# A change to a kernel

A Trainium2 kernel in raw Bass. Each change is traced through the code before it is run; then its result is given, and at the end why.

## The inputs

From the reference program:

~~~python
kernel_name = 'mk_flamingo_gated_d1_seqx_r8_ab9dc0'
~~~

The reference program's inputs, by name, type and shape:

~~~text
x: float32 [64, 64, 128]
ctx_1024: float32 [64, 64, 128]
g_xattn: float32 [1]
g_ffn: float32 [1]
L0_xattn_Wq: float32 [128, 128]
L0_xattn_bq: float32 [128]
L0_xattn_Wk: float32 [128, 128]
L0_xattn_bk: float32 [128]
L0_xattn_Wv: float32 [128, 128]
L0_xattn_bv: float32 [128]
L0_xattn_Wo: float32 [128, 128]
L0_xattn_bo: float32 [128]
L0_ffn_sg: float32 [352, 128]
L0_ffn_su: float32 [352, 128]
L0_ffn_sd: float32 [128, 352]
L0_ffn_rg: float32 [7, 352, 128]
L0_ffn_ru: float32 [7, 352, 128]
L0_ffn_rd: float32 [7, 128, 352]
L0_ffn_wr: float32 [7, 128]
L0_ffn_rb: float32 [7]
~~~

## The kernel

This version passes the check below. Parts that the changes do not touch are left out, as marked.

~~~python
from contextlib import ExitStack
import concourse.bass as bass
from concourse import mybir
F32 = mybir.dt.float32
F32R = mybir.dt.float32r
BF16 = mybir.dt.bfloat16
ALU = mybir.AluOpType
ACT = mybir.ActivationFunctionType
AX = mybir.AxisListType
P = 128
D = 128
B, L = 64, 64
H, DK = 16, 8
U = L // 2
I = 352
E = 8
GB = 8
NG = B // GB
GT = GB * L
NT = GT // P
CH = [(0, 128), (128, 128), (256, 96)]
NC_ = len(CH)
NS = E * NC_
HS = 5
VW = DK + 1
SCORES_AT = {6 + 3 * (b // 2) + b % 2: b for b in range(GB)}
TRANSPOSE_AT = {n + 1: b for n, b in SCORES_AT.items()}
CONTEXT_AT = {9 + 3 * m: m for m in range(NT)}
NORMALISE_AT = {n + 1: m for n, m in CONTEXT_AT.items()}
PROJECT_AT = {n + 2: m for n, m in CONTEXT_AT.items()}
QEXP_AT = {n - 3: b for n, b in SCORES_AT.items()}
BIG = 1e30
EPS = 1e-5
SCALE = float(DK) ** -0.5
def gated_block(nc, x, ctxT, gates, wq, bq, wk, bk, wv, bv, wo, bo, wgu, wd, wrT, rb, out):
    st = ExitStack()
    with st:
        def sb(name, shape, dt=F32):
            return st.enter_context(nc.sbuf_tensor(name, shape, dt))
        def sem(name):
            return st.enter_context(nc.semaphore(name))
        bank = [st.enter_context(nc.psum_tensor(f"bank{i}", [P, 512], F32)) for i in range(8)]
        ident = sb("ident", [P, P])
        quadpick = sb("quadpick", [P, GB, 4, L], BF16)
        picked = sb("picked", [P, GB, 4])
        quadmask = sb("quadmask", [P, 4])
        headsum = sb("headsum", [P, GB, P])
        rowmask = sb("rowmask", [P, 4])
        halfmask = sb("halfmask", [P, 2])
        pick16 = sb("pick16", [16, E, P], F32R)
# ... lines 51 to 53 left out
        bqk = sb("bqk", [P, 2])
# ... lines 55 to 63 left out
        GUW = E * 2 * I
        gu_hi = sb("gu_hi", [P, GUW], F32R)
        gu_lo = sb("gu_lo", [P, GUW], F32R)
        wd_hi = sb("wd_hi", [P, NC_, E * D], F32R)
        wd_lo = sb("wd_lo", [P, NC_, E * D], F32R)
# ... lines 69 to 83 left out
        qsq = xnT
# ... lines 85 to 89 left out
        bias = sb("bias", [P, L])
        seld = sb("seld", [P, 2, L])
        selP = sb("selP", [P, NT, H])
        vblk = sb("vblk", [P, GB * 8, 2, VW])
        mx = sb("mx", [P, 2, 8])
        prob = sb("prob", [P, 2, 8, L])
        pick16f = prob[0:16].rearrange("p s a k -> p (s a k)").rearrange("p (e n) -> p e n", e=E)
        probT = sb("probT", [P, 2, 512])
        vtmp = probT[:, 0].rearrange("p (b d) -> p b d", b=4)
# ... lines 99 to 105 left out
        lg = sb("lg", [P, NT, 7])
        lt = sb("lt", [P, NT, 7])
        oh1 = sb("oh1", [P, NT, 7])
        oh2 = sb("oh2", [P, NT, 7])
        rs = sb("rs", [P, 8, NT])
        W = sb("W", [P, NT, 8])
        W16 = sb("W16", [P, NT, 16])
        whi = sb("whi", [P, NT, 8], F32R)
        WT = sb("WT", [16, GT], F32R)
        work = sb("work", [P, 7168])
        wB = work[:, 0:1024].rearrange("p (s t) -> p s t", s=2)
        acc = work[:, 1024:1536]
        yw = work[:, 1536:2048]
        fin = work[:, 2048:2560].rearrange("p (m d) -> p m d", m=NT)
        x2keep = work[:, 2560:3072].rearrange("p (m d) -> p m d", m=NT)
        tg = work[:, 4096:5120].rearrange("p (s t) -> p s t", s=2)
        ag = work[:, 5120:6144].rearrange("p (s t) -> p s t", s=2)
        hg = work[:, 6144:7168].rearrange("p (s t) -> p s t", s=2)
        h_hi = sb("h_hi", [P, HS, GT], F32R)
        h_lo = sb("h_lo", [P, HS, GT], F32R)
        small_in = sem("small_in")
        wqkv_in = sem("wqkv_in")
        wgt_a_in = sem("wgt_a_in")
        wgt_b_in = sem("wgt_b_in")
        wgt_c_in = sem("wgt_c_in")
        wgt_c2_in = sem("wgt_c2_in")
        c_ident = sem("c_ident")
        c_gp = sem("c_gp")
        c_masks = sem("c_masks")
        c_zero = sem("c_zero")
        c_pick = sem("c_pick")
        rowmask_ok = sem("rowmask_ok")
        pick_ok = sem("pick_ok")
        tgate_ok = sem("tgate_ok")
        tbo_ok = sem("tbo_ok")
        wr_ok = sem("wr_ok")
        wgt_hi = sem("wgt_hi")
        wgt_lo = sem("wgt_lo")
        wgt_c_hi = sem("wgt_c_hi")
        wgt_c_lo = sem("wgt_c_lo")
        x_in = sem("x_in")
        ctx_in = sem("ctx_in")
        out_done = sem("out_done")
# ... lines 149 to 160 left out
        qsq_ok = sem("qsq_ok")
# ... lines 162 to 170 left out
        vtmp_ok = sem("vtmp_ok")
        vblk_ok = sem("vblk_ok")
# ... lines 173 to 195 left out
        lg_ok = sem("lg_ok")
        rt_ok = sem("rt_ok")
        dif_ok = sem("dif_ok")
        edif_ok = sem("edif_ok")
        w_ok = sem("w_ok")
# ... lines 201 to 211 left out
        lo_ok = sem("lo_ok")
# ... lines 213 to 218 left out
        arrived = sem("arrived")
# ... lines 220 to 223 left out
        def meet(eng):
            eng.drain().then_inc(arrived, 1)
            eng.wait_ge(go[eng.engine], 1)
            eng.sem_inc(go[eng.engine], -1)
        def meet_pool(gp):
            gp.drain()
            gp.wait_ge(arrived, 4)
            gp.sem_inc(arrived, -4)
            gp.sem_clear(counted)
            for sem_ in go.values():
                gp.sem_inc(sem_, 1)
        x_v = x.rearrange("(t p) d -> p t d", p=P)
        out_v = out.rearrange("(t p) d -> p t d", p=P)
        @block.sync
        def _(sp):
# ... lines 239 to 261 left out
            for dst, src in ((bqk[:, 0:1], bq.unsqueeze(1)), (bqk[:, 1:2], bk.unsqueeze(1)),
# ... lines 263 to 265 left out
                             (rb_b[:], rb.unsqueeze(0).broadcast_to([P, 7])),
                             (gate_in[:], gates.unsqueeze(0).broadcast_to([P, 2]))):
                sp.dma_start(dst, src).then_inc(small_in, 16)
            half = GUW // 2
            sp.dma_start(work[:, 0:half], wgu[:, 0:half]).then_inc(wgt_a_in, 16)
            sp.dma_start(work[:, half:GUW], wgu[:, half:GUW]).then_inc(wgt_b_in, 16)
            sp.dma_start(work[0:96, GUW:GUW + E * D].rearrange("p (e h) -> p e h", e=E),
                         wd[:, 256:352, :].rearrange("e i h -> i e h")).then_inc(wgt_c2_in, 16)
            next_group(1)
            sp.wait_ge(wgt_hi, 1)
            sp.wait_ge(wgt_lo, 1)
            for c in range(2):
                sp.dma_start(work[:, c * E * D:(c + 1) * E * D].rearrange("p (e h) -> p e h", e=E),
                             wd[:, c * P:(c + 1) * P, :].rearrange("e i h -> i e h")).then_inc(wgt_c_in, 16)
            sp.wait_ge(x_in, 32)
            sp.wait_ge(ctx_in, 64)
            meet(sp)
# ... lines 283 to 299 left out
        def _(gp):
# ... lines 301 to 317 left out
            gp.affine_select(out=pick16f, in_=pick16f, compare_op=ALU.not_equal, fill=1.0, base=-E,
                             pattern=[[-1, E], [0, P]], channel_multiplier=1).then_inc(c_pick, 1)
            def expand_queries(b):
                gp.tensor_tensor(
                    qexp[:, b], q[:, b * L:(b + 1) * L].unsqueeze(1).broadcast_to([P, 4, L]),
                    rowmask[:].unsqueeze(2).broadcast_to([P, 4, L]), ALU.mult).then_inc(qexp_ok, 1)
            def spread_values(hv):
                gp.wait_ge(vtmp_ok, hv + 1)
                for px in range(2):
                    src = vtmp.rearrange("p b (j x c d) -> p (b j) x c d", j=4, x=2, c=2)[:, :, px]
                    dst = vblk[:, hv * 32:hv * 32 + 32, px, 0:DK].rearrange("p (n c) d -> p n c d", c=2)
                    gp.tensor_scalar(dst, src, halfmask[:, px:px + 1], None, ALU.mult).then_inc(vblk_ok, 1)
            def attend(n):
                if n == 0:
                    gp.wait_ge(var_ok, 1)
                    gp.tensor_tensor(rstd[:], ve[:], negh[:], ALU.pow).then_inc(rstd_ok, 1)
                if n == 1:
                    gp.wait_ge(tbo_ok, 1)
                    gp.tensor_tensor(xpb[:], xg[:], tbo[:].unsqueeze(1).broadcast_to([P, NT, D]),
                                     ALU.add).then_inc(xpb_ok, 1)
                if n == 2:
                    gp.wait_ge(q_ok, 1)
                    gp.tensor_tensor(qsq[:], q[:], q[:], ALU.mult).then_inc(qsq_ok, 1)
                    gp.wait_ge(rowmask_ok, 1)
                    gp.wait_ge(c_zero, 8)
                if n in QEXP_AT:
                    expand_queries(QEXP_AT[n])
                if n == 5:
                    spread_values(0)
                if n == 7:
                    spread_values(1)
                if n == 21:
                    gp.wait_ge(var2_ok, 1)
                    gp.tensor_tensor(rstd2[:], ve2[:], negh[:], ALU.pow).then_inc(rstd2_ok, 1)
            def weights_lo():
                half = GUW // 2
                for k in range(2):
                    gp.wait_ge(wgt_hi, k + 1)
                    gp.tensor_tensor(gu_lo[:, k * half:(k + 1) * half], work[:, k * half:(k + 1) * half],
                                     gu_hi[:, k * half:(k + 1) * half].bitcast(F32),
                                     ALU.subtract).then_inc(wgt_lo, 1)
                gp.wait_ge(wgt_c_hi, 1)
                gp.tensor_tensor(wd_lo[0:96, 2], work[0:96, GUW:GUW + E * D], wd_hi[0:96, 2].bitcast(F32),
                                 ALU.subtract).then_inc(wgt_c_lo, 1)
                for c in range(2):
                    gp.wait_ge(wgt_c_hi, c + 2)
                    gp.tensor_tensor(wd_lo[:, c], work[:, c * E * D:(c + 1) * E * D],
                                     wd_hi[:, c].bitcast(F32), ALU.subtract).then_inc(wgt_c_lo, 1)
            def lo_part(n):
                w = CH[n % 3][1]
                gp.wait_ge(hi_ok, n + 1)
                gp.tensor_tensor(h_lo[0:w, n % HS], hg[0:w, n % 2], h_hi[0:w, n % HS].bitcast(F32),
                                 ALU.subtract).then_inc(lo_ok, 1)
            def add_expert(e):
                gp.wait_ge(yw_ok, e + 1)
                if e == 0:
                    gp.tensor_copy(acc, yw).then_inc(acc_ok, 1)
                else:
                    gp.wait_ge(acc_ok, e)
                    gp.tensor_tensor(acc, acc, yw, ALU.add).then_inc(acc_ok, 1)
            def iteration(experts, attention):
                for n in range(NS):
                    if attention and n == 0:
                        attend(0)
                    if experts and n >= 1:
                        lo_part(n - 1)
                    if experts and n % 3 == 2 and n >= 5:
                        add_expert((n - 5) // 3)
                    if attention and n > 0:
                        attend(n)
                if experts:
                    lo_part(NS - 1)
                    add_expert(E - 1)
            iteration(False, True)
            weights_lo()
            meet_pool(gp)
            iteration(True, True)
            meet_pool(gp)
# ... lines 396 to 400 left out
        def _(act):
            act.wait_ge(small_in, 16 * 7)
            act.activation(tgate[:], gate_in[:], ACT.Tanh).then_inc(tgate_ok, 1)
            def weights_hi():
                half = GUW // 2
                for k, arrived in enumerate((wgt_a_in, wgt_b_in)):
                    act.wait_ge(arrived, 16)
                    act.copy(gu_hi[:, k * half:(k + 1) * half],
                             work[:, k * half:(k + 1) * half]).then_inc(wgt_hi, 1)
                act.wait_ge(wgt_c2_in, 16)
                act.copy(wd_hi[0:96, 2], work[0:96, GUW:GUW + E * D]).then_inc(wgt_c_hi, 1)
                act.wait_ge(wgt_c_in, 32)
                for c in range(2):
                    act.copy(wd_hi[:, c], work[:, c * E * D:(c + 1) * E * D]).then_inc(wgt_c_hi, 1)
            def probT_copy(b):
                act.wait_ge(pT_ps, b + 1)
                if b == 0:
                    act.wait_ge(vblk_ok, 4)
                if b >= 2:
                    act.wait_ge(pv_ps, b - 1)
                act.copy(probT[:, b % 2], bank[6][:]).then_inc(pT_ok, 1)
# ... lines 422 to 426 left out
            def round_h(n):
                w = CH[n % 3][1]
                act.wait_ge(h_ok, n + 1)
                if n >= HS:
                    act.wait_ge(y_ps, (n - HS) // 3 + 1)
                act.copy(h_hi[0:w, n % HS], hg[0:w, n % 2]).then_inc(hi_ok, 1)
# ... lines 433 to 438 left out
            def weight_copy(e):
                act.wait_ge(wB_ps, e + 1)
                act.copy(wB[:, e % 2], bank[4][:]).then_inc(wB_ok, 1)
            def attend(n):
                if n == 1:
                    act.wait_ge(xnT_ps, 1)
                    act.copy(xnT[:], bank[5][:]).then_inc(xnT_ok, 1)
                if n == 2:
                    act.wait_ge(q_ps, 1)
                    act.activation(q[:], bank[6][:], ACT.Identity, bias=bqk[:, 0:1]).then_inc(q_ok, 1)
                    act.wait_ge(c_zero, 1)
                    for j in range(4):
                        r = slice(32 * j, 32 * j + 32)
                        act.activation(kquad[r, j], bank[7][r, :], ACT.Identity,
                                       bias=bqk[r, 1:2]).then_inc(k_ok, 1)
            def exponentials(b):
                act.wait_ge(sub_ok, b + 1)
                act.activation(prob[:, b % 2], prob[:, b % 2], ACT.Exp, scale=SCALE).then_inc(exp_ok, 1)
            def iteration(experts, attention):
                for n in range(NS):
# ... lines 459 to 466 left out
                    if experts:
                        if n >= 1:
                            round_h(n - 1)
                        if n == 2:
                            act.wait_ge(wT_ps, 1)
                            act.copy(WT[:], bank[4][0:16, :]).then_inc(wT_ok, 1)
                        if n == 1:
                            act.wait_ge(dif_ok, 1)
                            act.activation(rs[:, 3], rs[:, 2], ACT.Exp).then_inc(edif_ok, 1)
                        if n % 3 == 0 and n >= 3:
                            weight_copy(n // 3 - 1)
                    if attention:
                        attend(n)
                if experts:
                    weight_copy(E - 1)
                    round_h(NS - 1)
                if attention:
                    act.wait_ge(xn2T_ps, 1)
                    if experts:
                        act.wait_ge(u_ps, NS)
                    act.copy(xhi[:], bank[6][:]).then_inc(xhi_ok, 1)
            iteration(False, True)
            weights_hi()
            meet(act)
            iteration(True, True)
            meet(act)
# ... lines 493 to 497 left out
        def _(dve):
# ... lines 499 to 502 left out
            dve.wait_ge(c_zero, 4)
            dve.memset(halfmask[0:64, 0:1], 1.0).then_inc(c_zero, 1)
            dve.memset(halfmask[64:128, 1:2], 1.0).then_inc(c_zero, 1)
            dve.memset(vblk[0:64, :, 0, DK:VW], 1.0).then_inc(c_zero, 1)
            dve.memset(vblk[64:128, :, 1, DK:VW], 1.0).then_inc(c_zero, 1)
            dve.wait_ge(c_ident, 1)
            dve.tensor_reduce(picked[:], ident[:].rearrange("p (b j r) -> p b r j", b=GB, j=4), AX.X,
                              ALU.add).then_inc(c_zero, 1)
            dve.tensor_reduce(quadmask[:], ident[:].rearrange("p (b j r) -> p j b r", b=GB, j=4), AX.XY,
                              ALU.add).then_inc(c_zero, 1)
            dve.wait_ge(c_zero, 10)
            dve.tensor_copy(quadpick[:], picked[:].unsqueeze(3).broadcast_to([P, GB, 4, L])).then_inc(c_zero, 1)
            dve.wait_ge(c_masks, 1)
            dve.tensor_reduce(rowmask[:], headsum[:, 0, 0:H].rearrange("p (j r) -> p r j", r=4), AX.X,
                              ALU.add).then_inc(rowmask_ok, 1)
            dve.wait_ge(c_pick, 1)
            dve.tensor_copy(pick16[:], pick16f).then_inc(pick_ok, 1)
            def first_norm():
                for m in range(NT):
                    i = dve.bn_stats(stats[:, m], xg[:, m])
                i.then_inc(bn_ok, 1)
                dve.wait_ge(bn_ok, 1)
                for m in range(NT):
                    i = dve.bn_aggr(mv[:, m], stats[:, m])
                i.then_inc(mv_ok, 1)
                dve.wait_ge(mv_ok, 1)
                dve.tensor_scalar(ve[:], mv[:, :, 1], EPS, None, ALU.add).then_inc(var_ok, 1)
                dve.wait_ge(rstd_ok, 1)
                for m in range(NT):
                    i = dve.tensor_scalar(xn[:, m], xg[:, m], mv[:, m, 0:1], rstd[:, m:m + 1],
                                          ALU.subtract, ALU.mult)
                i.then_inc(xn_ok, 1)
# ... lines 535 to 605 left out
            def second_norm():
                dve.wait_ge(rstd2_ok, 1)
                for m in range(NT):
                    i = dve.tensor_scalar(xn2[:, m], x2[:, m], mv2[:, m, 0:1], rstd2[:, m:m + 1],
                                          ALU.subtract, ALU.mult)
                i.then_inc(xn2_ok, 1)
            def take_logits():
                dve.tensor_tensor(lg[:], bank[7][:, 0:NT * 8].rearrange("p (m e) -> p m e", e=8)[:, :, 0:7],
                                  rb_b[:].unsqueeze(1).broadcast_to([P, NT, 7]), ALU.add).then_inc(lg_ok, 1)
            def top2():
                k = [0]
                def step(ins):
                    k[0] += 1
                    ins.then_inc(rt_ok, 1)
                    dve.wait_ge(rt_ok, k[0])
                b7 = lambda a: a.unsqueeze(2).broadcast_to([P, NT, 7])
                first = firstof[:].unsqueeze(1).broadcast_to([P, NT, 7])
                m1, m2, dif, edif, den, w1, w2, v = (rs[:, i] for i in range(8))
                dve.wait_ge(lg_ok, 1)
                for top, pick in ((m1, oh1), (m2, oh2)):
                    step(dve.tensor_reduce(top, lg[:], AX.X, ALU.max))
                    step(dve.tensor_tensor(lt[:], lg[:], b7(top), ALU.is_equal))
                    step(dve.tensor_tensor(lt[:], lt[:], first, ALU.mult))
                    step(dve.tensor_reduce(v, lt[:], AX.X, ALU.max))
                    step(dve.tensor_tensor(pick[:], lt[:], b7(v), ALU.is_equal))
                    if pick is oh1:
                        dve.scalar_tensor_tensor(lg[:], oh1[:], -BIG, lg[:], ALU.mult, ALU.add).then_inc(w_ok, 1)
                        dve.wait_ge(w_ok, 1)
                dve.tensor_tensor(dif, m2, m1, ALU.subtract).then_inc(dif_ok, 1)
                dve.wait_ge(edif_ok, 1)
                dve.tensor_scalar(den, edif, 1.0, 2.0, ALU.add, ALU.mult).then_inc(w_ok, 1)
                dve.wait_ge(w_ok, 2)
                dve.reciprocal(w1, den).then_inc(w_ok, 1)
                dve.wait_ge(w_ok, 3)
                dve.tensor_tensor(w2, edif, w1, ALU.mult).then_inc(w_ok, 1)
                dve.tensor_tensor(oh1[:], oh1[:], b7(w1), ALU.mult).then_inc(w_ok, 1)
                dve.wait_ge(w_ok, 5)
                dve.tensor_tensor(oh2[:], oh2[:], b7(w2), ALU.mult).then_inc(w_ok, 1)
                dve.wait_ge(w_ok, 6)
                dve.tensor_tensor(W[:, :, 1:8], oh1[:], oh2[:], ALU.add).then_inc(w_ok, 1)
                dve.wait_ge(w_ok, 7)
                dve.tensor_copy(whi[:], W[:]).then_inc(w_ok, 1)
                dve.wait_ge(w_ok, 8)
                dve.tensor_copy(W16[:, :, 0:8], whi[:].bitcast(F32))
                dve.tensor_tensor(W16[:, :, 8:16], W[:], whi[:].bitcast(F32), ALU.subtract).then_inc(var_w, 1)
            def weigh(e):
                dve.wait_ge(y_ps, e + 1)
                dve.wait_ge(wB_ok, e + 1)
                if e >= 1:
                    dve.wait_ge(acc_ok, e)
                dve.tensor_tensor(yw, bank[4][:], wB[:, e % 2], ALU.mult).then_inc(yw_ok, 1)
# ... lines 657 to 674 left out
            def attend(n):
                if n == 3:
                    choose()
                if n == 4:
                    value_bias(0)
                if n == 5:
                    query_mask()
                if n == 6:
                    value_bias(1)
                if n in SCORES_AT:
                    softmax_shift(SCORES_AT[n])
                if n in PROJECT_AT:
                    residual(PROJECT_AT[n])
                if n == 20:
                    second_var()
                if n == 21:
                    second_norm()
            def iteration(experts, attention, finishing):
                if experts:
                    take_logits()
                for n in range(NS):
                    if attention and n == 0:
                        first_norm()
                    if attention and n in NORMALISE_AT:
                        normalise(NORMALISE_AT[n])
                    if experts:
                        hidden(n)
                        if n == 0:
                            if finishing:
                                finish(1)
                                dve.wait_ge(fin_ok, 1)
                            dve.tensor_copy(x2keep, x2[:]).then_inc(keep_ok, 1)
                            top2()
                        if n % 3 == 2 and n >= 5:
                            weigh((n - 5) // 3)
                    if attention:
                        attend(n)
                if attention:
                    dve.wait_ge(xhi_ok, 1)
                    dve.tensor_tensor(xlo[:], bank[6][:], xhi[:].bitcast(F32), ALU.subtract).then_inc(xlo_ok, 1)
                if experts:
                    weigh(E - 1)
            once()
            dve.wait_ge(x_in, 16)
            iteration(False, True, False)
# ... lines 720 to 728 left out
        def _(pe):
            def values(hv):
                if hv:
                    pe.wait_ge(vtmp_ok, 1)
                else:
                    pe.wait_ge(k_ok, 4)
                for b in range(4):
                    i = pe.matmul(bank[7][:, b * D:(b + 1) * D],
                                  ctx[:, hv * 4 + b].rearrange("p a l -> p (a l)"), wv_sb[:],
                                  start=True, stop=True)
                i.then_inc(v_ps, 1)
# ... lines 740 to 753 left out
            def prob_transposes(b):
                pe.wait_ge(exp_ok, b + 1)
                if b == 0:
                    pe.wait_ge(selP_ok, 2)
                else:
                    pe.wait_ge(pT_ok, b)
                for j in range(4):
                    i = pe.transpose(bank[6][:, j * P:(j + 1) * P],
                                     prob[:, b % 2, 2 * j:2 * j + 2].rearrange("p a k -> p (a k)"), ident[:])
                i.then_inc(pT_ps, 1)
            def context(b):
                pe.wait_ge(pT_ok, b + 1)
                pe.wait_ge(vblk_ok, 2 * (b // 4) + 2)
                if b == 0:
                    pe.wait_ge(vtmp_ok, 2)
                elif b % 2 == 0:
                    pe.wait_ge(x2_ok, b // 2)
                r = slice(64 * (b % 2), 64 * (b % 2) + 64)
                for n in range(8):
                    i = pe.matmul(bank[7][r, n * 2 * VW:(n + 1) * 2 * VW], probT[:, b % 2, n * 64:(n + 1) * 64],
                                  vblk[:, b * 8 + n].rearrange("p x v -> p (x v)"), start=True, stop=True)
                i.then_inc(pv_ps, 1)
# ... lines 776 to 781 left out
            def second_transposes():
                pe.wait_ge(xn2_ok, 1)
                pe.wait_ge(pT_ok, GB)
                for m in range(NT):
                    i = pe.transpose(bank[6][:, m * P:(m + 1) * P], xn2[:, m], ident[:])
                i.then_inc(xn2T_ps, 1)
# ... lines 788 to 799 left out
            def spread_weight(e):
                if e == 0:
                    pe.wait_ge(wT_ok, 1)
                else:
                    pe.wait_ge(yw_ok, e)
                pe.matmul(bank[4][:], pick16[:, e], WT[:], start=True, stop=True).then_inc(wB_ps, 1)
# ... lines 806 to 812 left out
                    for k, (wt, xx) in enumerate(((gu_hi, xhi), (gu_hi, xlo), (gu_lo, xhi))):
                        i = pe.matmul(bank[bk_][0:w, :], wt[:, o:o + w], xx[:], start=k == 0, stop=k == 2)
                    i.then_inc(sem_, 1)
            def down(e):
                pe.wait_ge(lo_ok, 3 * e + 3)
                pe.wait_ge(wB_ok, e + 1)
                for c in range(3):
                    w = CH[c][1]
                    sl = (3 * e + c) % HS
                    for k, (wt, hh) in enumerate(((wd_hi, h_hi), (wd_hi, h_lo), (wd_lo, h_hi))):
                        i = pe.matmul(bank[4][:], wt[0:w, c, e * D:(e + 1) * D], hh[0:w, sl],
                                      start=c == 0 and k == 0, stop=c == 2 and k == 2)
                i.then_inc(y_ps, 1)
# ... lines 826 to 831 left out
            def attend(n):
# ... lines 833 to 848 left out
                if n == 5:
                    pe.wait_ge(seld_ok, 1)
                    pe.transpose(bank[6][:, 0:P], seld[:].rearrange("p a l -> p (a l)"),
                                 ident[:]).then_inc(selT_ps, 1)
                    values(1)
                if n in SCORES_AT:
                    scores(SCORES_AT[n])
                if n in TRANSPOSE_AT:
                    prob_transposes(TRANSPOSE_AT[n])
                if n in CONTEXT_AT:
                    context(2 * CONTEXT_AT[n])
                    context(2 * CONTEXT_AT[n] + 1)
                if n in NORMALISE_AT:
                    ctx_transpose(NORMALISE_AT[n])
                if n in PROJECT_AT:
                    project(PROJECT_AT[n])
            def iteration(experts, attention, finishing):
                for n in range(NS):
                    if experts:
                        gate_up(n)
                        if n == 0 and finishing:
                            sum_transposes(1)
                        if n == 2:
                            if finishing:
                                pe.wait_ge(fin_ok, 1)
                            weight_transposes()
                        if n % 3 == 0 and n >= 3:
                            spread_weight(n // 3 - 1)
                        if n % 3 == 1 and n >= 4:
                            down((n - 4) // 3)
                    if attention:
                        if experts and n == 1:
                            pe.wait_ge(lg_ok, 1)
                        attend(n)
                if attention:
                    second_transposes()
                if experts:
                    spread_weight(E - 1)
                    down(E - 1)
                if attention:
                    logits()
            pe.wait_ge(c_ident, 1)
            pe.wait_ge(c_masks, 1)
            pe.wait_ge(c_zero, 11)
            pe.wait_ge(wqkv_in, 64)
            pe.wait_ge(ctx_in, 32)
            pe.wait_ge(wr_ok, 2)
            iteration(False, True, False)
            meet(pe)
            pe.wait_ge(pick_ok, 1)
            pe.wait_ge(wgt_lo, 2)
            pe.wait_ge(wgt_c_lo, 3)
            iteration(True, True, False)
            meet(pe)
            with pe.Fori(2, NG):
# ... lines 904 to 908 left out
def kernel(**inputs):
# ... lines 910 to 917 left out
    down = np.concatenate([a["L0_ffn_sd"][None], a["L0_ffn_rd"]])
# ... lines 919 to 930 left out
    args = [nc.dram_tensor(f"in_{k}", v.shape, _mybir.dt.from_np(v.dtype), kind="ExternalInput").ap()
            for k, v in arrays.items()]
    y = nc.dram_tensor("out_y", (B * L, D), _mybir.dt.float32, kind="ExternalOutput").ap()
# ... lines 934 to 937 left out
~~~

## The check

Each version is built for the chip and then run in the instruction-level simulator with its race detector on. The run must end, and the outputs must be finite and agree with the reference within bounds. A version can fail by a data race, a semaphore race, a deadlock, NaN or inf, wrong values, a read of memory that it has not written, or a refusal by the build. The simulator fills memory that was never written with NaN and refuses most reads of bytes that still belong to an earlier tile.

## Change 1, to the kernel above

~~~diff
--- before.py
+++ after.py
@@ -21,14 +21,20 @@
 CH = [(0, 128), (128, 128), (256, 96)]
 NC_ = len(CH)
 NS = E * NC_
-HS = 5
+HS = 7
 VW = DK + 1
-SCORES_AT = {6 + 3 * (b // 2) + b % 2: b for b in range(GB)}
+SCORES_AT = {8 + 3 * (b // 2) + b % 2: b for b in range(GB)}
 TRANSPOSE_AT = {n + 1: b for n, b in SCORES_AT.items()}
-CONTEXT_AT = {9 + 3 * m: m for m in range(NT)}
+CONTEXT_AT = {11 + 3 * m: m for m in range(NT)}
 NORMALISE_AT = {n + 1: m for n, m in CONTEXT_AT.items()}
 PROJECT_AT = {n + 2: m for n, m in CONTEXT_AT.items()}
 QEXP_AT = {n - 3: b for n, b in SCORES_AT.items()}
+DOWN_AT = {7: 0, 9: 1, 11: 2, **{3 * e + 4: e for e in range(3, E - 1)}}
+SPREAD_AT = {n - 1: e for n, e in DOWN_AT.items()}
+WEIGH_AT = {n + 1: e for n, e in DOWN_AT.items()}
+WT_AT = 6
+GUP = 4
+SPLIT_AT = {8 + 2 * k: k for k in range(GUP + NC_)}
 BIG = 1e30
 EPS = 1e-5
 SCALE = float(DK) ** -0.5
@@ -112,23 +118,19 @@
         W16 = sb("W16", [P, NT, 16])
         whi = sb("whi", [P, NT, 8], F32R)
         WT = sb("WT", [16, GT], F32R)
-        work = sb("work", [P, 7168])
+        work = sb("work", [P, 6144])
         wB = work[:, 0:1024].rearrange("p (s t) -> p s t", s=2)
         acc = work[:, 1024:1536]
         yw = work[:, 1536:2048]
         fin = work[:, 2048:2560].rearrange("p (m d) -> p m d", m=NT)
         x2keep = work[:, 2560:3072].rearrange("p (m d) -> p m d", m=NT)
-        tg = work[:, 4096:5120].rearrange("p (s t) -> p s t", s=2)
-        ag = work[:, 5120:6144].rearrange("p (s t) -> p s t", s=2)
-        hg = work[:, 6144:7168].rearrange("p (s t) -> p s t", s=2)
+        tg = work[:, 3072:4096].rearrange("p (s t) -> p s t", s=2)
+        ag = work[:, 4096:5120].rearrange("p (s t) -> p s t", s=2)
+        hg = work[:, 5120:6144].rearrange("p (s t) -> p s t", s=2)
         h_hi = sb("h_hi", [P, HS, GT], F32R)
         h_lo = sb("h_lo", [P, HS, GT], F32R)
         small_in = sem("small_in")
         wqkv_in = sem("wqkv_in")
-        wgt_a_in = sem("wgt_a_in")
-        wgt_b_in = sem("wgt_b_in")
-        wgt_c_in = sem("wgt_c_in")
-        wgt_c2_in = sem("wgt_c2_in")
         c_ident = sem("c_ident")
         c_gp = sem("c_gp")
         c_masks = sem("c_masks")
@@ -139,10 +141,10 @@
         tgate_ok = sem("tgate_ok")
         tbo_ok = sem("tbo_ok")
         wr_ok = sem("wr_ok")
+        gu_in = [sem(f"gu_in{k}") for k in range(GUP)]
+        wd_in = [sem(f"wd_in{c}") for c in range(NC_)]
         wgt_hi = sem("wgt_hi")
         wgt_lo = sem("wgt_lo")
-        wgt_c_hi = sem("wgt_c_hi")
-        wgt_c_lo = sem("wgt_c_lo")
         x_in = sem("x_in")
         ctx_in = sem("ctx_in")
         out_done = sem("out_done")
@@ -232,6 +234,16 @@
             gp.sem_clear(counted)
             for sem_ in go.values():
                 gp.sem_inc(sem_, 1)
+        def raw_weights(k):
+            w = GUW // GUP
+            if k < GUP:
+                return work[:, k * w:(k + 1) * w]
+            c = k - GUP
+            return work[0:CH[c][1], c * w:c * w + E * D]
+        def split_weights(k, gate_up, down):
+            if k < GUP:
+                return gate_up[:, k * GUW // GUP:(k + 1) * GUW // GUP]
+            return down[0:CH[k - GUP][1], k - GUP]
         x_v = x.rearrange("(t p) d -> p t d", p=P)
         out_v = out.rearrange("(t p) d -> p t d", p=P)
         @block.sync
@@ -266,17 +278,13 @@
                              (rb_b[:], rb.unsqueeze(0).broadcast_to([P, 7])),
                              (gate_in[:], gates.unsqueeze(0).broadcast_to([P, 2]))):
                 sp.dma_start(dst, src).then_inc(small_in, 16)
-            half = GUW // 2
-            sp.dma_start(work[:, 0:half], wgu[:, 0:half]).then_inc(wgt_a_in, 16)
-            sp.dma_start(work[:, half:GUW], wgu[:, half:GUW]).then_inc(wgt_b_in, 16)
-            sp.dma_start(work[0:96, GUW:GUW + E * D].rearrange("p (e h) -> p e h", e=E),
-                         wd[:, 256:352, :].rearrange("e i h -> i e h")).then_inc(wgt_c2_in, 16)
+            for k in range(GUP):
+                sp.dma_start(raw_weights(k), wgu[:, k * GUW // GUP:(k + 1) * GUW // GUP]).then_inc(gu_in[k], 16)
             next_group(1)
-            sp.wait_ge(wgt_hi, 1)
-            sp.wait_ge(wgt_lo, 1)
-            for c in range(2):
-                sp.dma_start(work[:, c * E * D:(c + 1) * E * D].rearrange("p (e h) -> p e h", e=E),
-                             wd[:, c * P:(c + 1) * P, :].rearrange("e i h -> i e h")).then_inc(wgt_c_in, 16)
+            for c, (c0, w) in enumerate(CH):
+                sp.wait_ge(wgt_lo, c + 1)
+                sp.dma_start(raw_weights(GUP + c).rearrange("p (e h) -> p e h", e=E),
+                             wd[:, c0:c0 + w, :].rearrange("e i h -> i e h")).then_inc(wd_in[c], 16)
             sp.wait_ge(x_in, 32)
             sp.wait_ge(ctx_in, 64)
             meet(sp)
@@ -321,12 +329,6 @@
                 gp.tensor_tensor(
                     qexp[:, b], q[:, b * L:(b + 1) * L].unsqueeze(1).broadcast_to([P, 4, L]),
                     rowmask[:].unsqueeze(2).broadcast_to([P, 4, L]), ALU.mult).then_inc(qexp_ok, 1)
-            def spread_values(hv):
-                gp.wait_ge(vtmp_ok, hv + 1)
-                for px in range(2):
-                    src = vtmp.rearrange("p b (j x c d) -> p (b j) x c d", j=4, x=2, c=2)[:, :, px]
-                    dst = vblk[:, hv * 32:hv * 32 + 32, px, 0:DK].rearrange("p (n c) d -> p n c d", c=2)
-                    gp.tensor_scalar(dst, src, halfmask[:, px:px + 1], None, ALU.mult).then_inc(vblk_ok, 1)
             def attend(n):
                 if n == 0:
                     gp.wait_ge(var_ok, 1)
@@ -337,32 +339,16 @@
                                      ALU.add).then_inc(xpb_ok, 1)
                 if n == 2:
                     gp.wait_ge(q_ok, 1)
-                    gp.tensor_tensor(qsq[:], q[:], q[:], ALU.mult).then_inc(qsq_ok, 1)
                     gp.wait_ge(rowmask_ok, 1)
-                    gp.wait_ge(c_zero, 8)
                 if n in QEXP_AT:
                     expand_queries(QEXP_AT[n])
-                if n == 5:
-                    spread_values(0)
-                if n == 7:
-                    spread_values(1)
-                if n == 21:
+                if n == 22:
                     gp.wait_ge(var2_ok, 1)
                     gp.tensor_tensor(rstd2[:], ve2[:], negh[:], ALU.pow).then_inc(rstd2_ok, 1)
-            def weights_lo():
-                half = GUW // 2
-                for k in range(2):
-                    gp.wait_ge(wgt_hi, k + 1)
-                    gp.tensor_tensor(gu_lo[:, k * half:(k + 1) * half], work[:, k * half:(k + 1) * half],
-                                     gu_hi[:, k * half:(k + 1) * half].bitcast(F32),
-                                     ALU.subtract).then_inc(wgt_lo, 1)
-                gp.wait_ge(wgt_c_hi, 1)
-                gp.tensor_tensor(wd_lo[0:96, 2], work[0:96, GUW:GUW + E * D], wd_hi[0:96, 2].bitcast(F32),
-                                 ALU.subtract).then_inc(wgt_c_lo, 1)
-                for c in range(2):
-                    gp.wait_ge(wgt_c_hi, c + 2)
-                    gp.tensor_tensor(wd_lo[:, c], work[:, c * E * D:(c + 1) * E * D],
-                                     wd_hi[:, c].bitcast(F32), ALU.subtract).then_inc(wgt_c_lo, 1)
+            def weights_lo(k):
+                gp.wait_ge(wgt_hi, k + 1)
+                gp.tensor_tensor(split_weights(k, gu_lo, wd_lo), raw_weights(k),
+                                 split_weights(k, gu_hi, wd_hi).bitcast(F32), ALU.subtract).then_inc(wgt_lo, 1)
             def lo_part(n):
                 w = CH[n % 3][1]
                 gp.wait_ge(hi_ok, n + 1)
@@ -381,15 +367,16 @@
                         attend(0)
                     if experts and n >= 1:
                         lo_part(n - 1)
-                    if experts and n % 3 == 2 and n >= 5:
-                        add_expert((n - 5) // 3)
+                    if experts and n in WEIGH_AT:
+                        add_expert(WEIGH_AT[n])
                     if attention and n > 0:
                         attend(n)
+                    if not experts and n in SPLIT_AT:
+                        weights_lo(SPLIT_AT[n])
                 if experts:
                     lo_part(NS - 1)
                     add_expert(E - 1)
             iteration(False, True)
-            weights_lo()
             meet_pool(gp)
             iteration(True, True)
             meet_pool(gp)
@@ -401,17 +388,15 @@
         def _(act):
             act.wait_ge(small_in, 16 * 7)
             act.activation(tgate[:], gate_in[:], ACT.Tanh).then_inc(tgate_ok, 1)
-            def weights_hi():
-                half = GUW // 2
-                for k, arrived in enumerate((wgt_a_in, wgt_b_in)):
-                    act.wait_ge(arrived, 16)
-                    act.copy(gu_hi[:, k * half:(k + 1) * half],
-                             work[:, k * half:(k + 1) * half]).then_inc(wgt_hi, 1)
-                act.wait_ge(wgt_c2_in, 16)
-                act.copy(wd_hi[0:96, 2], work[0:96, GUW:GUW + E * D]).then_inc(wgt_c_hi, 1)
-                act.wait_ge(wgt_c_in, 32)
-                for c in range(2):
-                    act.copy(wd_hi[:, c], work[:, c * E * D:(c + 1) * E * D]).then_inc(wgt_c_hi, 1)
+            def weights_hi(k):
+                act.wait_ge(gu_in[k] if k < GUP else wd_in[k - GUP], 16)
+                act.copy(split_weights(k, gu_hi, wd_hi), raw_weights(k)).then_inc(wgt_hi, 1)
+            def spread_values(hv):
+                act.wait_ge(vtmp_ok, hv + 1)
+                for px in range(2):
+                    src = vtmp.rearrange("p b (j x c d) -> p (b j) x c d", j=4, x=2, c=2)[:, :, px]
+                    dst = vblk[:, hv * 32:hv * 32 + 32, px, 0:DK].rearrange("p (n c) d -> p n c d", c=2)
+                    act.activation(dst, src, ACT.Copy, scale=halfmask[:, px:px + 1]).then_inc(vblk_ok, 1)
             def probT_copy(b):
                 act.wait_ge(pT_ps, b + 1)
                 if b == 0:
@@ -446,11 +431,16 @@
                 if n == 2:
                     act.wait_ge(q_ps, 1)
                     act.activation(q[:], bank[6][:], ACT.Identity, bias=bqk[:, 0:1]).then_inc(q_ok, 1)
+                    act.activation(qsq[:], bank[6][:], ACT.Square, bias=bqk[:, 0:1]).then_inc(qsq_ok, 1)
                     act.wait_ge(c_zero, 1)
                     for j in range(4):
                         r = slice(32 * j, 32 * j + 32)
                         act.activation(kquad[r, j], bank[7][r, :], ACT.Identity,
                                        bias=bqk[r, 1:2]).then_inc(k_ok, 1)
+                if n == 5:
+                    spread_values(0)
+                if n == 7:
+                    spread_values(1)
             def exponentials(b):
                 act.wait_ge(sub_ok, b + 1)
                 act.activation(prob[:, b % 2], prob[:, b % 2], ACT.Exp, scale=SCALE).then_inc(exp_ok, 1)
@@ -467,26 +457,27 @@
                     if experts:
                         if n >= 1:
                             round_h(n - 1)
-                        if n == 2:
+                        if n == WT_AT:
                             act.wait_ge(wT_ps, 1)
                             act.copy(WT[:], bank[4][0:16, :]).then_inc(wT_ok, 1)
-                        if n == 1:
+                        if n == 4:
                             act.wait_ge(dif_ok, 1)
                             act.activation(rs[:, 3], rs[:, 2], ACT.Exp).then_inc(edif_ok, 1)
-                        if n % 3 == 0 and n >= 3:
-                            weight_copy(n // 3 - 1)
+                        if n in SPREAD_AT:
+                            weight_copy(SPREAD_AT[n])
                     if attention:
                         attend(n)
+                    if not experts and n in SPLIT_AT:
+                        weights_hi(SPLIT_AT[n])
                 if experts:
+                    round_h(NS - 1)
                     weight_copy(E - 1)
-                    round_h(NS - 1)
                 if attention:
                     act.wait_ge(xn2T_ps, 1)
                     if experts:
                         act.wait_ge(u_ps, NS)
                     act.copy(xhi[:], bank[6][:]).then_inc(xhi_ok, 1)
             iteration(False, True)
-            weights_hi()
             meet(act)
             iteration(True, True)
             meet(act)
@@ -505,19 +496,20 @@
             dve.memset(halfmask[64:128, 1:2], 1.0).then_inc(c_zero, 1)
             dve.memset(vblk[0:64, :, 0, DK:VW], 1.0).then_inc(c_zero, 1)
             dve.memset(vblk[64:128, :, 1, DK:VW], 1.0).then_inc(c_zero, 1)
-            dve.wait_ge(c_ident, 1)
-            dve.tensor_reduce(picked[:], ident[:].rearrange("p (b j r) -> p b r j", b=GB, j=4), AX.X,
-                              ALU.add).then_inc(c_zero, 1)
-            dve.tensor_reduce(quadmask[:], ident[:].rearrange("p (b j r) -> p j b r", b=GB, j=4), AX.XY,
-                              ALU.add).then_inc(c_zero, 1)
-            dve.wait_ge(c_zero, 10)
-            dve.tensor_copy(quadpick[:], picked[:].unsqueeze(3).broadcast_to([P, GB, 4, L])).then_inc(c_zero, 1)
-            dve.wait_ge(c_masks, 1)
-            dve.tensor_reduce(rowmask[:], headsum[:, 0, 0:H].rearrange("p (j r) -> p r j", r=4), AX.X,
-                              ALU.add).then_inc(rowmask_ok, 1)
-            dve.wait_ge(c_pick, 1)
-            dve.tensor_copy(pick16[:], pick16f).then_inc(pick_ok, 1)
-            def first_norm():
+            def masks():
+                dve.wait_ge(c_ident, 1)
+                dve.tensor_reduce(picked[:], ident[:].rearrange("p (b j r) -> p b r j", b=GB, j=4), AX.X,
+                                  ALU.add).then_inc(c_zero, 1)
+                dve.tensor_reduce(quadmask[:], ident[:].rearrange("p (b j r) -> p j b r", b=GB, j=4), AX.XY,
+                                  ALU.add).then_inc(c_zero, 1)
+                dve.wait_ge(c_zero, 10)
+                dve.tensor_copy(quadpick[:], picked[:].unsqueeze(3).broadcast_to([P, GB, 4, L])).then_inc(c_zero, 1)
+                dve.wait_ge(c_masks, 1)
+                dve.tensor_reduce(rowmask[:], headsum[:, 0, 0:H].rearrange("p (j r) -> p r j", r=4), AX.X,
+                                  ALU.add).then_inc(rowmask_ok, 1)
+                dve.wait_ge(c_pick, 1)
+                dve.tensor_copy(pick16[:], pick16f).then_inc(pick_ok, 1)
+            def first_stats():
                 for m in range(NT):
                     i = dve.bn_stats(stats[:, m], xg[:, m])
                 i.then_inc(bn_ok, 1)
@@ -527,6 +519,7 @@
                 i.then_inc(mv_ok, 1)
                 dve.wait_ge(mv_ok, 1)
                 dve.tensor_scalar(ve[:], mv[:, :, 1], EPS, None, ALU.add).then_inc(var_ok, 1)
+            def first_norm():
                 dve.wait_ge(rstd_ok, 1)
                 for m in range(NT):
                     i = dve.tensor_scalar(xn[:, m], xg[:, m], mv[:, m, 0:1], rstd[:, m:m + 1],
@@ -612,40 +605,40 @@
             def take_logits():
                 dve.tensor_tensor(lg[:], bank[7][:, 0:NT * 8].rearrange("p (m e) -> p m e", e=8)[:, :, 0:7],
                                   rb_b[:].unsqueeze(1).broadcast_to([P, NT, 7]), ALU.add).then_inc(lg_ok, 1)
-            def top2():
-                k = [0]
-                def step(ins):
-                    k[0] += 1
+            b7 = lambda a: a.unsqueeze(2).broadcast_to([P, NT, 7])
+            m1, m2, dif, edif, den, w1, w2, v = (rs[:, i] for i in range(8))
+            def pick_expert(top, pick, k):
+                def step(i, ins):
                     ins.then_inc(rt_ok, 1)
-                    dve.wait_ge(rt_ok, k[0])
-                b7 = lambda a: a.unsqueeze(2).broadcast_to([P, NT, 7])
+                    dve.wait_ge(rt_ok, 5 * k + i)
                 first = firstof[:].unsqueeze(1).broadcast_to([P, NT, 7])
-                m1, m2, dif, edif, den, w1, w2, v = (rs[:, i] for i in range(8))
-                dve.wait_ge(lg_ok, 1)
-                for top, pick in ((m1, oh1), (m2, oh2)):
-                    step(dve.tensor_reduce(top, lg[:], AX.X, ALU.max))
-                    step(dve.tensor_tensor(lt[:], lg[:], b7(top), ALU.is_equal))
-                    step(dve.tensor_tensor(lt[:], lt[:], first, ALU.mult))
-                    step(dve.tensor_reduce(v, lt[:], AX.X, ALU.max))
-                    step(dve.tensor_tensor(pick[:], lt[:], b7(v), ALU.is_equal))
-                    if pick is oh1:
-                        dve.scalar_tensor_tensor(lg[:], oh1[:], -BIG, lg[:], ALU.mult, ALU.add).then_inc(w_ok, 1)
-                        dve.wait_ge(w_ok, 1)
+                dve.wait_ge(lg_ok, k + 1)
+                step(1, dve.tensor_reduce(top, lg[:], AX.X, ALU.max))
+                step(2, dve.tensor_tensor(lt[:], lg[:], b7(top), ALU.is_equal))
+                step(3, dve.tensor_tensor(lt[:], lt[:], first, ALU.mult))
+                step(4, dve.tensor_reduce(v, lt[:], AX.X, ALU.max))
+                step(5, dve.tensor_tensor(pick[:], lt[:], b7(v), ALU.is_equal))
+            def first_expert():
+                pick_expert(m1, oh1, 0)
+                dve.scalar_tensor_tensor(lg[:], oh1[:], -BIG, lg[:], ALU.mult, ALU.add).then_inc(lg_ok, 1)
+            def second_expert():
+                pick_expert(m2, oh2, 1)
                 dve.tensor_tensor(dif, m2, m1, ALU.subtract).then_inc(dif_ok, 1)
+            def expert_weights():
                 dve.wait_ge(edif_ok, 1)
                 dve.tensor_scalar(den, edif, 1.0, 2.0, ALU.add, ALU.mult).then_inc(w_ok, 1)
+                dve.wait_ge(w_ok, 1)
+                dve.reciprocal(w1, den).then_inc(w_ok, 1)
                 dve.wait_ge(w_ok, 2)
-                dve.reciprocal(w1, den).then_inc(w_ok, 1)
-                dve.wait_ge(w_ok, 3)
                 dve.tensor_tensor(w2, edif, w1, ALU.mult).then_inc(w_ok, 1)
                 dve.tensor_tensor(oh1[:], oh1[:], b7(w1), ALU.mult).then_inc(w_ok, 1)
+                dve.wait_ge(w_ok, 4)
+                dve.tensor_tensor(oh2[:], oh2[:], b7(w2), ALU.mult).then_inc(w_ok, 1)
                 dve.wait_ge(w_ok, 5)
-                dve.tensor_tensor(oh2[:], oh2[:], b7(w2), ALU.mult).then_inc(w_ok, 1)
+                dve.tensor_tensor(W[:, :, 1:8], oh1[:], oh2[:], ALU.add).then_inc(w_ok, 1)
                 dve.wait_ge(w_ok, 6)
-                dve.tensor_tensor(W[:, :, 1:8], oh1[:], oh2[:], ALU.add).then_inc(w_ok, 1)
+                dve.tensor_copy(whi[:], W[:]).then_inc(w_ok, 1)
                 dve.wait_ge(w_ok, 7)
-                dve.tensor_copy(whi[:], W[:]).then_inc(w_ok, 1)
-                dve.wait_ge(w_ok, 8)
                 dve.tensor_copy(W16[:, :, 0:8], whi[:].bitcast(F32))
                 dve.tensor_tensor(W16[:, :, 8:16], W[:], whi[:].bitcast(F32), ALU.subtract).then_inc(var_w, 1)
             def weigh(e):
@@ -685,35 +678,46 @@
                     softmax_shift(SCORES_AT[n])
                 if n in PROJECT_AT:
                     residual(PROJECT_AT[n])
-                if n == 20:
+                if n == 22:
                     second_var()
-                if n == 21:
-                    second_norm()
             def iteration(experts, attention, finishing):
                 if experts:
                     take_logits()
                 for n in range(NS):
                     if attention and n == 0:
-                        first_norm()
+                        first_stats()
                     if attention and n in NORMALISE_AT:
                         normalise(NORMALISE_AT[n])
                     if experts:
+                        if n in WEIGH_AT:
+                            weigh(WEIGH_AT[n])
+                        if attention and n == NS - 1:
+                            second_norm()
                         hidden(n)
-                        if n == 0:
+                        if n == 1:
                             if finishing:
                                 finish(1)
                                 dve.wait_ge(fin_ok, 1)
                             dve.tensor_copy(x2keep, x2[:]).then_inc(keep_ok, 1)
-                            top2()
-                        if n % 3 == 2 and n >= 5:
-                            weigh((n - 5) // 3)
+                        if n == 2:
+                            first_expert()
+                        if n == 4:
+                            second_expert()
+                        if n == 5:
+                            expert_weights()
+                    elif n == NS - 1:
+                        second_norm()
+                    if attention and n == 0:
+                        first_norm()
                     if attention:
+                        if not experts and n == 1:
+                            masks()
                         attend(n)
+                if experts:
+                    weigh(E - 1)
                 if attention:
                     dve.wait_ge(xhi_ok, 1)
                     dve.tensor_tensor(xlo[:], bank[6][:], xhi[:].bitcast(F32), ALU.subtract).then_inc(xlo_ok, 1)
-                if experts:
-                    weigh(E - 1)
             once()
             dve.wait_ge(x_in, 16)
             iteration(False, True, False)
@@ -813,10 +817,12 @@
                     for k, (wt, xx) in enumerate(((gu_hi, xhi), (gu_hi, xlo), (gu_lo, xhi))):
                         i = pe.matmul(bank[bk_][0:w, :], wt[:, o:o + w], xx[:], start=k == 0, stop=k == 2)
                     i.then_inc(sem_, 1)
-            def down(e):
-                pe.wait_ge(lo_ok, 3 * e + 3)
+            def down(e, between=None):
                 pe.wait_ge(wB_ok, e + 1)
                 for c in range(3):
+                    pe.wait_ge(lo_ok, 3 * e + c + 1)
+                    if between is not None and c == 2:
+                        between()
                     w = CH[c][1]
                     sl = (3 * e + c) % HS
                     for k, (wt, hh) in enumerate(((wd_hi, h_hi), (wd_hi, h_lo), (wd_lo, h_hi))):
@@ -853,8 +859,6 @@
                     values(1)
                 if n in SCORES_AT:
                     scores(SCORES_AT[n])
-                if n in TRANSPOSE_AT:
-                    prob_transposes(TRANSPOSE_AT[n])
                 if n in CONTEXT_AT:
                     context(2 * CONTEXT_AT[n])
                     context(2 * CONTEXT_AT[n] + 1)
@@ -862,42 +866,46 @@
                     ctx_transpose(NORMALISE_AT[n])
                 if n in PROJECT_AT:
                     project(PROJECT_AT[n])
+                if n in TRANSPOSE_AT:
+                    prob_transposes(TRANSPOSE_AT[n])
             def iteration(experts, attention, finishing):
                 for n in range(NS):
                     if experts:
                         gate_up(n)
                         if n == 0 and finishing:
                             sum_transposes(1)
-                        if n == 2:
+                        if n == WT_AT:
                             if finishing:
                                 pe.wait_ge(fin_ok, 1)
                             weight_transposes()
-                        if n % 3 == 0 and n >= 3:
-                            spread_weight(n // 3 - 1)
-                        if n % 3 == 1 and n >= 4:
-                            down((n - 4) // 3)
+                        if n in SPREAD_AT:
+                            spread_weight(SPREAD_AT[n])
+                        if n in DOWN_AT:
+                            down(DOWN_AT[n])
                     if attention:
                         if experts and n == 1:
                             pe.wait_ge(lg_ok, 1)
+                        if not experts:
+                            if n == 3:
+                                pe.wait_ge(c_masks, 1)
+                            if n == 8:
+                                pe.wait_ge(c_zero, 11)
                         attend(n)
-                if attention:
-                    second_transposes()
                 if experts:
                     spread_weight(E - 1)
-                    down(E - 1)
+                    down(E - 1, second_transposes if attention else None)
+                elif attention:
+                    second_transposes()
                 if attention:
                     logits()
             pe.wait_ge(c_ident, 1)
-            pe.wait_ge(c_masks, 1)
-            pe.wait_ge(c_zero, 11)
             pe.wait_ge(wqkv_in, 64)
             pe.wait_ge(ctx_in, 32)
             pe.wait_ge(wr_ok, 2)
             iteration(False, True, False)
             meet(pe)
             pe.wait_ge(pick_ok, 1)
-            pe.wait_ge(wgt_lo, 2)
-            pe.wait_ge(wgt_c_lo, 3)
+            pe.wait_ge(wgt_lo, GUP + NC_)
             iteration(True, True, False)
             meet(pe)
             with pe.Fori(2, NG):
~~~

### Trace

1. The hunks in order.
 - Constants: HS 5→7; SCORES_AT starts at 8; CONTEXT_AT at 11; new DOWN_AT, SPREAD_AT, WEIGH_AT, WT_AT=6, GUP=4, SPLIT_AT.
 - `work` 7168→6144; tg, ag, hg move down by 1024.
 - Semaphores: gu_in[4] and wd_in[3] replace the wgt_* loads; wgt_c_hi and wgt_c_lo go.
 - raw_weights and split_weights helpers; sp loads in pieces.
 - gp: spread_values and qsq leave; weights_lo(k) runs inside iteration; rstd2 moves to n=22.
 - act: weights_hi(k), spread_values and qsq arrive; the tail swaps round_h and weight_copy.
 - dve: masks() deferred to n=1; first_stats split off; top2 split in three; second_norm at n=23; weigh moves before hidden.
 - pe: down waits per chunk and takes `between`; transposes follow project; waits on c_masks and c_zero move to n=3 and n=8.

2. Maps. SCORES_AT = {8:0, 9:1, 11:2, 12:3, 14:4, 15:5, 17:6, 18:7}; TRANSPOSE 9,10,12,13,15,16,18,19; CONTEXT 11,14,17,20; NORMALISE 12,15,18,21; PROJECT 13,16,19,22; QEXP 5,6,8,9,11,12,14,15. DOWN = {7:0, 9:1, 11:2, 13:3, 16:4, 19:5, 22:6}; SPREAD 6,8,10,12,15,18,21; WEIGH 8,10,12,14,17,20,23. Expert 7 is in the tail. SPLIT is 8,10,…,20 for k=0..6. All lie below 24.

3. Raw weights. GUW = 8·2·352 = 5632, w = 1408. Pieces end at 5632 ≤ 6144. For wd, `c * w:c * w + E * D` spans 0:1024, 1408:2432, 2816:3840, each inside piece c. sp waits `wgt_lo` ≥ c+1 before overwriting piece c; weights_lo(c) is the last reader and itself waits for wgt_hi c+1, so the act read is done as well. Are the wgt_lo increments ordered? One engine in queue order makes them, so c+1 means pieces 0..c. split_weights: `gate_up[:, k * GUW // GUP:...]` gives k·1408, matching. h_hi and h_lo grow by 2·2·512·4 = 8192 bytes, work shrinks by 4096: net 4096 bytes per partition. The unseen declarations keep the total from being formed.

4. Does sp reach the wd loads without a cycle? next_group(1) comes before the waits and is partly unseen; previously wgt_hi and wgt_lo waits also followed it. If it waits on something of the first iteration, the engines make that progress without sp. The second wd loads come before meet. act at n=16 waits wd_in[0], which needs wgt_lo 1 from gp n=8. If next_group(1) needed a buffer that the first iteration frees late, act at n=16 would stall on it. xg is read by `xpb` and first_norm early, ctx by values(1) at n=5; nothing printed makes a later read.

5. Does Pool stall in a circle? gp at n=8 runs expand_queries then weights_lo(0), which waits wgt_hi 1 from act n=8. act at n=8 has its own unseen lines for probT_copy and exponentials. pe scores(b) waits qexp; QEXP at n−3 precedes. At n=11 gp expands b=4; act's n=10 weights_hi needs only gu_in. Reuse of qexp has one slot per b, `qexp[:, b]`, so no slot wait. No cycle in the printed lines.

6. spread_values on act. `act.activation(dst, src, ACT.Copy, scale=halfmask[:, px:px + 1])`: scale as a [P,1] SBUF operand is legal by the Trainium skill's ScalarE page. The wait on `c_zero` ≥ 8 left gp at n=2. Who now orders the memsets of halfmask and vblk before act? Act at n=2 waits only `c_zero, 1`. At n=5 act waits vtmp_ok 1, which DVE's value_bias(0) at n=4 increments. DVE increments c_zero 5..8 earlier in its own queue, and `dve.wait_ge(c_zero, 10)` in masks() at n=1 precedes value_bias, so all earlier DVE writes were seen complete before vtmp_ok. The masks call comes before attend(n) of n=1; value_bias is at n=4. That closes halfmask and vblk through vtmp_ok.

7. rowmask: gp waits rowmask_ok at n=2 and masks increments it at DVE n=1. masks waits c_ident, c_masks, c_pick, all from gp setup, before gp's iteration. No cycle. `c_pick`: pick16f aliases prob[0:16]; prob is next written by DVE softmax_shift at n=8, after masks on DVE's queue; is the pick16 read complete? pick_ok is waited only by pe, but the write and read are on one DVE queue with many waits between. The Trainium skill says an instruction is not safe for read-after-write without a wait, but write-after-read is in order of streaming; the previous code had the same adjacency with more distance, and choose and value_bias still lie between.

8. c_zero counts. masks adds three: picked and quadmask bring it to 10, quadpick to 11. pe waits 11 at n=8, first scores at 8. choose at DVE n=3 may read quadmask; c_zero ≥ 10 was waited on DVE. first_stats before masks uses neither. headsum: pe waits c_masks at n=3. Which pe line at n ≤ 2 would read headsum is not shown; xnT, q and k are the printed users there.

9. qsq aliases xnT: `qsq = xnT`. act writes qsq at n=2 after q_ps ≥ 1. Previously gp wrote after q_ok, which implied q_ps 1. The readers of xnT are the q and perhaps the k projection; are both complete at q_ps 1? The k result and its ordering live in left-out pe lines; q is from xnT while kquad comes from bank 7, which holds the context projection by name, and the old write had the same ordering edge. Square with bias of bank 6 equals q². Does bank 6 stay until both act reads finish? The pe guard for the next bank-6 write: earlier q_ok sufficed for the read of bank 6 by act; now qsq's read comes after q_ok. The next bank-6 write by pe is the `seld` transpose at n=5, behind seld_ok, which follows choose. A write that follows qsq's consumption waits qsq_ok, which is incremented after the read. Closed as far as printed.

10. gp attend(2) drops qsq; q_ok, rowmask_ok stay for expand_queries. act's WAR on qsq in later iterations: xnT copy at n=1 waits xnT_ps; matmul readers of qsq are long past and meet separates iterations.

11. lg_ok now counts 2: take_logits 1, first_expert 2. pe waits lg_ok 1 once, before bank 7 reuse; take_logits is the first increment on DVE queue. pick_expert waits k+1; rt_ok 1..5 then 6..10. w_ok: den 1, w1 2, w2 3, oh1 4, oh2 5, W 6, whi 7, waits 1,2,4,5,6,7. w2 at 3 is covered by 4. dif reads m1 and m2: rt_ok 10 covers both. oh1 scaling at n=5 after lg update waited lg_ok 2 at n=4. Semaphores reset at meet, as before.

12. act n=4 waits dif_ok from DVE n=4; DVE n=5 waits edif_ok. DVE hidden(4) precedes second_expert and needs act gate_tanh; act at n=4 has round_h(3) needing h_ok 4 = hidden(3). If act's n=4 head has gate work, it comes before dif_ok. No cycle. `weight_transposes` at pe n=6 waits var_w, from DVE n=5. pe at 5 runs gate_up(5), which needs bank release by hidden(3 or 4); fine.

13. h slots. round_h(n) for n ≥ 7 waits y_ps (n−7)//3+1. n=7: 1; it runs at act iteration 8; down(0) is pe n=7, waiting lo_ok 3 and wB_ok 1 from act weight_copy(0) at n=6. Slot of n=7 is slot 0, expert 0: right. n=10 at act 11 needs y_ps 2 (pe 9); n=13 at 14 needs y_ps 3 (pe 11); n=16 at 17 needs 4 (pe 13); n=19 at 20 needs 5 (16); n=22 at 23 needs 6 (19). n=23: (16)//3+1=6. lo_part writes h_lo after hi_ok, covered. down(2) at pe 11 needs lo_ok 9 = parts 0..8, done in act 9. down(3) at 13 needs 12, act 12. Fine.

14. Bank 4: WT transposes n=6, act copy WT, spread(0) waits wT_ok, weight_copy(0) at act n=6, down(0) waits wB_ok, weigh(0) DVE n=8 yw_ok 1, spread(1) at pe 8 waits yw_ok 1. At DVE 8 weigh(0) precedes hidden(8); pe 8 gate_up(8) comes before spread, needing an earlier hidden. Act n=8 weight_copy(1) waits wB_ps 2, needs yw_ok 1, needs y_ps 1 from pe 7: resolved. wB slot e%2: weight_copy(2) overwrites slot 0 after spread(2), itself after yw_ok 2. Fine.

15. Tail. act: round_h(23) then weight_copy(7); pe spread(7) waits yw_ok 7 (DVE n=23 weigh(6)). down(7) waits wB_ok 8, lo_ok 22, 23, then 24, then between = second_transposes into bank 6, waiting xn2_ok (DVE n=23 before hidden(23)) and pT_ok 8. Bank 6 versus gate_up's banks: act's `u_ps, NS` wait before copying xhi hints that gate_up reads xhi. DVE second_norm at 23 waits rstd2_ok from gp n=22, which waits var2_ok from DVE second_var n=22, after residual(3). add_expert(6) at gp 23 waits yw_ok 7 from DVE weigh(6) at 23. No cycle. DVE weigh(7) waits y_ps 8 before xlo; act xhi waits xn2T_ps; pe down's middle issues it; no circle. The between call interrupts a bank 4 accumulation group with bank 6 writes: other bank, bits kept.

16. In the first iteration, n=23 second_norm comes before attend(23); second_var at 22 in attend after residual(3). gp at n=22 waits var2_ok. Good. context(b) waits pT_ok, which at pe 11 for b=0,1 needs transposes at 9 and 10; prob_transposes(2) at 12 now after ctx_transpose; vtmp aliasing probT: probT_copy(0) waits vblk_ok 4, now act's own increments at n=5 and 7, before b=0's copy at n ≥ 9. Count 4 fits.

17. Work aliasing: tg at 3072:4096 follows x2keep ending 3072; hg ends 6144. Pieces of wd reach 3840 and are read before the meet, experts start after. pe waits wgt_lo 7 = GUP+NC_. x2keep now at DVE n=1; x2 is rewritten by residual at n=13 or later; fin_ok waits match. finish(1) reads sums from sum_transposes at pe n=0, whose bank must survive to DVE n=1; DVE hidden(1) precedes finish(1), and pe's attend(0..1) may reuse that bank, in left-out lines.

18. Forecast. No printed wait lacks its increment and no moved read lost its order. The riskiest new access is act's spread_values reading halfmask without c_zero 8; `act.wait_ge(vtmp_ok, hv + 1)` closes it through DVE's `dve.wait_ge(c_zero, 10)`. The remaining doubt is in left-out lines: the SBUF total, bank 6 after q_ok, and the sum_transposes bank. The expected result is a pass.

Verdict before the run: it passes the check (chance of passing: 70 in 100).

### Result

The version passed the check.

## Why change 1 passed

A near version deadlocked:

~~~text
DeadlockException: Deadlock detected!
simulate(): machine quiescent with 11 timeline(s) still parked — deadlock:
  Core 0: PE waits for DVE, DVE waits for PE.
  The program has branches, so an instruction said to be still to come may never run.
  Core 0: PE is stuck at I-2721 (Matmult, kernel.py:809): yw_ok (Sem189) is 1 and must be >= 2. DVE I-1528 (TensorTensor, kernel.py:649) would add 1, but comes 3 instructions after I-1522, where DVE is stuck; 22 more instructions would add to it.
[cut]
~~~

From that version to this one:

~~~diff
--- before.py
+++ after.py
@@ -30,5 +30,5 @@
 PROJECT_AT = {n + 2: m for n, m in CONTEXT_AT.items()}
 QEXP_AT = {n - 3: b for n, b in SCORES_AT.items()}
-DOWN_AT = {7: 0, 9: 1, **{3 * e + 4: e for e in range(2, E - 1)}}
+DOWN_AT = {7: 0, 9: 1, 11: 2, **{3 * e + 4: e for e in range(3, E - 1)}}
 SPREAD_AT = {n - 1: e for n, e in DOWN_AT.items()}
 WEIGH_AT = {n + 1: e for n, e in DOWN_AT.items()}
~~~

Every engine follows one schedule, so the delicate part is the hand-over of bank 4 between experts. In one trip the PE runs `if n in SPREAD_AT: spread_weight(...)` before `if n in DOWN_AT: down(...)`. For e ≥ 1, `spread_weight(e)` waits `yw_ok` ≥ e. That value comes from `weigh(e - 1)`, which waits `y_ps` ≥ e from `down(e - 1)`. With `SPREAD_AT = {n - 1: e ...}`, the code therefore requires each down to lie at least two trips after the one before.

`11: 2` gives downs at 7, 9, 11, 13, 16, 19, 22, so the spreads at 8, 10, 12, 15, 18, 21 each follow the previous down.

The near version lets the comprehension place expert 2 at 10. Spread 2 then falls in trip 9, ahead of `down(1)` in that same trip. The PE waits for `yw_ok` 2 while the down that leads to it stands behind the wait. The message agrees: "yw_ok (Sem189) is 1 and must be >= 2", PE and DVE waiting on each other, the missing increment from DVE I-1528. The printed part of the message does not name what DVE is stuck on. The rule comes from the code, confirmed by the message. Behaviour on a chip: not run.

The trace in hindsight. The forecast was right. Step 14 reached the right lines but worked through only spread 1, in trip 8 after `down(0)` in trip 7; it did not state the two-trip gap. The tables of step 2 hold it: down 1 at 9, spread 2 at 10. Step 18 ranked a different access first.

Step 7 is false in "the Trainium skill says" that "write-after-read is in order of streaming": its VectorE page states no such rule. Step 13 places `lo_ok` 9 and 12 in act 9 and act 12; `lo_part` raises `lo_ok` on Pool, in Pool's trips 9 and 12, so its conclusion stands.

Steps 4, 5, 8, 9, 12, 16 and 17 rest in part on left-out lines, as does step 6, since the `vtmp_ok` increment is not printed. Step 18's "No printed wait lacks its increment" cannot be checked from print. The pass settles, for this check, the SBUF total, bank 6 after `q_ok` and the `sum_transposes` bank.

To carry over. When a schedule table of trips is edited and one engine runs a waiting step before the producing step within a trip, check for every entry, the irregular ones at the join first, that the step feeding the wait falls in an earlier trip.
